# A change to a kernel

A Trainium2 kernel in raw Bass. Each change is traced through the code before it is run; then its result is given, and at the end why.

## The inputs

The reference program's inputs, by name, type and shape:

~~~text
x: float32 [64, 128, 512]
cond_512: float32 [64, 256]
L0_cond_k_aff_w: float32 [512, 256]
L0_cond_k_aff_b: float32 [512]
L0_cond_k_w: float32 [512, 512]
L0_cond_k_b: float32 [512]
L0_cond_o_aff_w: float32 [512, 256]
L0_cond_o_aff_b: float32 [512]
L0_cond_o_w: float32 [512, 512]
L0_cond_o_b: float32 [512]
L1_cond_W_dec: float32 [256, 15390]
L1_cond_b_dec: float32 [15390]
L1_cond_V: float32 [30, 512]
~~~

## The kernel

This version passes the check below. Parts that the changes do not touch are left out, as marked.

~~~python
import concourse.bass as bass
from concourse import mybir
from contextlib import ExitStack
def cond_resid_kernel(
    nc: bass.Bass,
    x: bass.AP,
    cond: bass.AP,
    k_aff_w: bass.AP,
    k_aff_b: bass.AP,
    k_w: bass.AP,
    k_b: bass.AP,
    o_aff_w: bass.AP,
    o_aff_b: bass.AP,
    o_w: bass.AP,
    o_b: bass.AP,
    W_dec: bass.AP,
    b_dec: bass.AP,
    V: bass.AP,
    out: bass.AP,
):
    f32 = mybir.dt.float32
    f32r = mybir.dt.float32r
    ALU = mybir.AluOpType
    ACT = mybir.ActivationFunctionType
    AX = mybir.AxisListType
    B, N, F = x.shape
    S = cond.shape[1]
    K = V.shape[0]
    H = 16
    D = F // H
    P = 128
    Q = 4
    T = B // Q
    KT = F // P
    ST = S // P
    TOK = Q * N
    GG = N // 8
    E = 2 * H
    KS = 9
    AS = 8
    DQ = 2
    KP = 32
    SCALE = float(D) ** -0.5
    EPS = 1e-8
    SK, DK, SO, DO = range(4)
    NPAR = 4 * KT * Q
    ctx = ExitStack()
    with ctx:
        def sb(name, shape, dt=f32):
            return ctx.enter_context(nc.sbuf_tensor(name, shape, dt))
        def sem(name):
            return ctx.enter_context(nc.semaphore(name))
        arena = sb("arena", [P, 2 * 8192 + 6 * 2048 + 3 * 2048])
        at = [0]
        def cut(n):
            at[0] += n
            return arena[:, at[0] - n:at[0]]
        k_diag = cut(8192)
        p_diag = cut(8192)
# ... lines 60 to 65 left out
        an = cut(2048)
# ... lines 67 to 103 left out
        blast = sb("blast", [P, 1])
        ct = sb("ct", [P, ST, B])
        spare = xtb[:, 2048:4096]
        dem, root, inv = (spare[:, n * 2 * KT * B:(n + 1) * 2 * KT * B].rearrange("p (w n) -> p w n", w=2)
                          for n in range(3))
        v_rep = spare[:, 3 * 2 * KT * B:3 * 2 * KT * B + F]
        sty2 = ust[:, :, :, :].rearrange("p (w f) q k -> p w (f q k)", w=2).rearrange("p w (f b) -> p w f b", b=B)
        cond_sb = kn[0:B, 0:S]
        aff_in = xtb[:, 0:2048].rearrange("p (w t s) -> p w t s", w=2, t=KT)
# ... lines 113 to 115 left out
        CI = 8
        CH = P // CI
        CC = CI * K
        NC = 8
        NX = 4
# ... lines 121 to 125 left out
        u_dram = nc.dram_tensor("u_scratch", [T, P, KT, Q, KP], f32)
        Gp = ctx.enter_context(nc.psum_tensor("Gp", [P, 4, TOK], f32))
        Wp = ctx.enter_context(nc.psum_tensor("Wp", [P, 4, TOK], f32))
        def g_bank(j):
            return Gp[:, j, :]
        def w_bank(j):
            return Wp[:, j, :]
# ... lines 133 to 145 left out
        pe_dem, dve_dem = sem("pe_dem"), sem("dve_dem")
        dve_sum, act_root, dve_newton = sem("dve_sum"), sem("act_root"), sem("dve_newton")
# ... lines 148 to 150 left out
        pe_u, act_u, pe_ut, dve_u, dve_pad = (
            sem(n) for n in ("pe_u", "act_u", "pe_ut", "dve_u", "dve_pad"))
# ... lines 153 to 159 left out
        pe_t, pe_q, pe_s, pe_v, pe_pv, pe_o, pe_z, pe_y, pe_x = (
            sem(n) for n in ("pe_t", "pe_q", "pe_s", "pe_v", "pe_pv", "pe_o", "pe_z", "pe_y", "pe_x"))
# ... lines 162 to 165 left out
        act_hi, act_xtb, act_k, act_v, act_exp, act_aq, act_ahi, act_z, act_y, act_bp = (
            sem(n) for n in ("act_hi", "act_xtb", "act_k", "act_v", "act_exp", "act_aq", "act_ahi", "act_z", "act_y", "act_bp"))
        dve_sub, dve_rsum, dve_inv, dve_prob, dve_turned = (
            sem(n) for n in ("dve_sub", "dve_rsum", "dve_inv", "dve_prob", "dve_turned"))
        dve_lo, dve_max, dve_bp, dve_alo, dve_x1, dve_kp, dve_y = (
            sem(n) for n in ("dve_lo", "dve_max", "dve_bp", "dve_alo", "dve_x1", "dve_kp", "dve_y"))
        def steps(eng, body):
            for t in range(T + 1):
                body(t, t % 3, t < T - 1, t < T, t >= 1)
        def later(t):
            return t >= 2
        def place(n):
            return n if n < NC + NX else (n - NC - NX) % NC
        def chunks_there(n):
            return sum(place(k) == place(n) for k in range(n + 1))
        def chunk_before(n):
            return max((k for k in range(n) if place(k) == place(n)), default=None)
        def u_bank(n):
            return w_bank(2 + n % 2) if n < CH else g_bank(n % 2)
        def y_by_act(t):
            return 2 if t >= T - 2 else 1
        def y_there(eng, t, b):
            if b < y_by_act(t):
                eng.wait_ge(act_y, max(t, 2 * t - T + 2) + 1 + b)
            else:
                eng.wait_ge(dve_y, min(3 * t, 2 * t + T - 2) + b + 1 - y_by_act(t))
        def lo_there(eng, t, i):
            if t == T - 2 and i < 2:
                eng.wait_ge(pool_alo, i + 1)
            else:
                eng.wait_ge(dve_alo, 4 * t + i + 1 - (2 if t >= T - 2 else 0))
        def group(a, part, col):
            return a[D * part:D * (part + 1), TOK * col:TOK * (col + 1)]
        block = ctx.enter_context(nc.Block())
        @block.sync
        def _(sp):
            sp.dma_start(cond_sb, cond[:, :]).then_inc(ld_cond, 16)
            def load_affine(w, weight, offset):
                sp.dma_start(aff_in[:, w], weight.rearrange("(t p) s -> p t s", p=P)).then_inc(ld_aff[w], 16)
                sp.dma_start(aff_b[:, w, :], offset.rearrange("(t p) -> p t", p=P),
                             allow_slow_non_contiguous=True).then_inc(ld_small[w], 16)
            load_affine(0, k_aff_w, k_aff_b)
            sp.dma_start(w_in[0], k_w.rearrange("(t p) i -> p t i", p=P)).then_inc(ld_w[0], 16)
            load_affine(1, o_aff_w, o_aff_b)
            sp.dma_start(xtok_v, x[0:Q].rearrange("q n f -> n q f")).then_inc(x_in, 16)
            for w, a in enumerate((k_b, o_b)):
                sp.dma_start(bias[:, w, :], a.rearrange("(t p) -> p t", p=P),
                             allow_slow_non_contiguous=True).then_inc(ld_bias, 16)
            def load_chunk(n):
                pair, ch = n // CH, n % CH
                if chunk_before(n) is not None:
                    sp.wait_ge(pe_u, chunk_before(n) + 1)
                src = W_dec[:, 2 * pair * P * K:2 * (pair + 1) * P * K].rearrange("(m p) (h c) -> p m h c", p=P, h=2)
                for m in range(ST):
                    sp.dma_start(wc[place(n)][:, m], src[:, m, :, ch * CC:(ch + 1) * CC]).then_inc(ld_wc[place(n)], 16)
# ... lines 221 to 228 left out
            def load_x(n):
                sp.wait_ge(pe_t, 4 * n)
                sp.dma_start(xtok_v, x[Q * n:Q * (n + 1)].rearrange("q n f -> n q f")).then_inc(x_in, 16)
            load_x(1)
            for n in range(12, 24):
                load_chunk(n)
            def store_u(it):
                sp.wait_ge(dve_u, 16 * (it // 2 + 1))
                sp.dma_start(u_dram[:, :, it, :, :].rearrange("t p q k -> p t q k"), us[it]).then_inc(st_u[it], 16)
# ... lines 238 to 242 left out
            def body(t, r, nxt, cur, prev):
# ... lines 244 to 252 left out
                if nxt:
                    sp.wait_ge(pe_s, 4 * (t + 1))
                    sp.wait_ge(dve_kp, t + 2)
                    for q in range(2):
                        p = slice(32 * q, 32 * (q + 1))
                        sp.dma_start(bds[p, q, :], kp[p, :, :, :].rearrange("p g c e -> p (g c e)"))\
                          .then_inc(k_placed, 16)
                if not prev:
                    store_u(3)
                    store_u(2)
                if t < T - 2:
                    sp.wait_ge(act_aq, 4 * (t + 1))
                    if not prev:
# ... lines 266 to 269 left out
                    for n in range(AS):
                        k, q = n // Q, n % Q
                        sp.dma_start(group(an, k, q), group(aq, q, k)).then_inc(a_moved, 16)
                if cur:
                    if prev:
                        sp.wait_ge(pe_z, t)
                    else:
# ... lines 277 to 288 left out
        def _(pool):
# ... lines 290 to 294 left out
            pool.memset(blast[:, :], 0.0).then_inc(padded, 1)
            pool.memset(v_rep, 0.0).then_inc(padded, 1)
            pool.wait_ge(padded, 3)
            pool.dma_start(wlast[:, :, 0:K], W_dec[:, F * K:(F + 1) * K].rearrange("(m p) k -> p m k", p=P))\
                .then_inc(ld_v, 16)
            pool.dma_start(bdec[:, :, :], b_dec[0:F * K].rearrange("(t p k) -> p t k", p=P, k=K)).then_inc(ld_v, 16)
            for q in range(Q):
                pool.dma_start(blast[KP * q:KP * q + K, :], b_dec[F * K:(F + 1) * K].rearrange("(k a) -> k a", a=1))\
                    .then_inc(ld_v, 16)
                pool.dma_start(v_rep[KP * q:KP * q + K, :], V[:, :]).then_inc(ld_v, 16)
            pool.memset(k_diag[:, 0:4096], 0.0).then_inc(zeroed, 1)
            pool.wait_ge(pe_w, 8)
# ... lines 307 to 309 left out
            pool.wait_ge(zeroed, 3)
            pool.wait_ge(dve_kp, 1)
            for q in range(Q):
                p = slice(32 * q, 32 * (q + 1))
                pool.dma_start(bds[p, q, :], kp[p, :, :, :].rearrange("p g c e -> p (g c e)")).then_inc(k0_placed, 16)
            def body(t, r, nxt, cur, prev):
# ... lines 316 to 321 left out
                if nxt:
                    pool.wait_ge(pe_s, 4 * (t + 1))
                    pool.wait_ge(dve_kp, t + 2)
                    for q in range(2, Q):
                        p = slice(32 * q, 32 * (q + 1))
# ... lines 327 to 354 left out
        def _(pe):
# ... lines 356 to 360 left out
            def turn_affine(w):
                pe.wait_ge(ld_aff[w], 16)
                for s in range(ST):
                    for f in range(KT):
                        last = pe.transpose((g_bank(s), w_bank(2 + s))[w][:, f * P:(f + 1) * P],
                                            aff_in[:, w, f, s * P:(s + 1) * P], ident[:, :])
                    last.then_inc(pe_aff, 1)
            def style(w):
                pe.wait_ge(act_ct, 1)
                pe.wait_ge(act_aff, 2 * w + 2)
                for f in range(KT):
                    for s in range(ST):
                        last = pe.matmul(w_bank(w)[:, f * B:(f + 1) * B], aff_t[:, w, s, f * P:(f + 1) * P],
                                         ct[:, s, :], start=(s == 0), stop=(s == ST - 1))
                last.then_inc(pe_sty, 1)
            def u_chunk(n):
                pe.wait_ge(ld_wc[place(n)], 32 * chunks_there(n))
                if n >= 2:
                    pe.wait_ge(act_u, n - 1)
                for m in range(ST):
                    for h in range(2):
                        last = pe.matmul(u_bank(n)[B * h:B * (h + 1), 0:CC], ct[:, m, :], wc[place(n)][:, m, h, :],
                                         start=(m == 0), stop=(m == ST - 1))
                last.then_inc(pe_u, 1)
            def transpose_u(pair, groups):
                pe.wait_ge(act_u, CH * (pair + 1))
                for n in groups:
                    bank = (g_bank, w_bank)[pair](n % 4)
                    if n >= 4:
                        pe.wait_ge(dve_u, 2 * (8 * pair + n - 3))
                    for k in range(4 * n, min(4 * n + 4, K)):
                        last = pe.transpose(bank[:, (k % 4) * P:(k % 4 + 1) * P],
                                            u_raw.rearrange("p (i k) -> p i k", k=K)[:, :, k], ident[:, :])
                    last.then_inc(pe_ut, 1)
            def demodulation(w, o):
                if o == 0:
                    pe.wait_ge(act_wsq, 4 * (w + 1))
                    pe.wait_ge(dve_sty, w + 1)
                for i in range(KT):
                    last = pe.matmul(w_bank(w)[:, o * B:(o + 1) * B], w_sq[w][:, i, o * P:(o + 1) * P],
                                     sty2[:, w, i, :], start=(i == 0), stop=(i == KT - 1))
                if o == KT - 1:
                    last.then_inc(pe_dem, 1)
            def project(w, tiles, bank, done, bank_free, part_ready, part_used=None):
                for i in range(KT):
                    part_ready(i)
# ... lines 407 to 416 left out
            def turn_weights(w, i):
                for o in range(KT):
                    last = pe.transpose(g_bank(i)[:, o * P:(o + 1) * P], w_in[w][:, o, i * P:(i + 1) * P],
                                        ident[:, :])
                last.then_inc(pe_w, 1)
            turn_affine(0)
            style(0)
            pe.wait_ge(ld_w[0], 16)
            for i in range(KT):
                turn_weights(0, i)
            turn_affine(1)
            style(1)
            pe.wait_ge(x_in, 16)
            for i in range(KT):
                pe.wait_ge(dve_wlo, i + 1)
# ... lines 432 to 437 left out
                def bank_free(m):
                    pe.wait_ge(dve_lo, m + 1)
                def part_ready(i):
                    if m == 0:
                        pe.wait_ge(act_hi, i + 1)
                        pe.wait_ge(dve_lo, i + 1)
# ... lines 444 to 450 left out
                for q in range(Q):
                    last = pe.matmul(g_bank(k)[D * q:D * (q + 1), :], ident[p, p], group(kn, k, q), start=True, stop=True)
            last.then_inc(pe_k0, 1)
            for n in range(6, 8):
                u_chunk(n)
            pe.wait_ge(ld_w[1], 16)
            pe.wait_ge(dve_kp, 1)
            for i in range(KT):
                turn_weights(1, i)
            for n in range(8, 12):
                u_chunk(n)
            for o in range(KT):
                demodulation(1, o)
            for n in range(12, CH):
                u_chunk(n)
            pe.wait_ge(ld_v, 16 * (2 + 2 * Q))
            pe.wait_ge(dve_sum, 2)
            for q in range(Q):
                for s in range(ST):
# ... lines 470 to 476 left out
            def body(t, r, nxt, cur, prev):
                def turn_x(n, tiles):
                    pe.wait_ge(x_in, 16 * (n + 1))
                    for i in tiles:
                        if n == 1:
                            pe.wait_ge(act_ul, 1)
                        elif n == 2:
                            pe.wait_ge(dve_u, 2 * (13 + i))
                        elif i < 3:
                            pe.wait_ge(dve_x1, 4 * (t - 1) + i + 1)
                        for q in range(Q):
                            last = pe.transpose(w_bank(i)[:, q * N:(q + 1) * N], xtok_v[:, q, i * P:(i + 1) * P],
                                                ident[:, :])
                        last.then_inc(pe_t, 1)
                if not prev:
                    turn_x(1, range(KT))
                if cur:
                    pe.wait_ge(dve_kp, t + 1)
                    if prev:
                        pe.wait_ge(k_placed, 32 * t)
# ... lines 497 to 522 left out
                def regroup(n):
                    pe.wait_ge(act_aq, 4 * (n + 1))
                    for q in range(Q):
                        p = slice(D * q, D * (q + 1))
                        for k in range(4):
                            last = pe.matmul(w_bank(q)[D * k:D * (k + 1), :], ident[p, p], group(aq, q, k),
                                             start=True, stop=True)
                        last.then_inc(pe_an, 1)
                def k_projection(*tiles):
                    def bank_free(m):
                        pe.wait_ge(act_v, 4 * t + m + 1)
                    def part_ready(i):
                        if 0 in tiles:
                            pe.wait_ge(act_hi, 4 * (t + 1) + i + 1)
                            pe.wait_ge(dve_lo, 4 * (t + 1) + i + 1)
                    project(0, tiles, w_bank, pe_q, bank_free, part_ready, pe_hilo if 3 in tiles else None)
# ... lines 539 to 555 left out
                if prev:
                    def bank_free(m):
                        if nxt:
                            pe.wait_ge(act_k, 4 * (t + 1) + m + 1)
                        elif cur:
                            pe.wait_ge(act_v, 4 * t + m + 1)
                        else:
                            pe.wait_ge(act_an, 4 + 1)
                            pe.wait_ge(dve_an, 3)
                    def part_ready(i):
                        pe.wait_ge(act_ahi, 4 * (t - 1) + i + 1)
                        lo_there(pe, t - 1, i)
                    def o_part(m, i):
                        if m == 0:
                            part_ready(i)
                        if i == 0:
                            bank_free(m)
                        for n, (a, b) in enumerate(((w_hi, hi), (w_hi, lo), (w_lo, hi))):
                            last = pe.matmul(w_bank(m), a[1][:, i, m * P:(m + 1) * P], b[:, i, :],
                                             start=(i == 0 and n == 0), stop=(i == KT - 1 and n == 2))
                        if i == KT - 1:
                            last.then_inc(pe_o, 1)
                    if nxt:
                        for m in (0, 2):
# ... lines 580 to 595 left out
                if not prev:
                    for n in range(CH + 6, 2 * CH):
                        u_chunk(n)
                    pe.wait_ge(act_k, 8)
                    transpose_u(1, range(4))
                if cur:
                    pe.wait_ge(act_v, 4 * (t + 1))
                    for j in range(4):
                        if j % 2 == 0:
                            pe.wait_ge(dve_bp, 2 * t + j // 2 + 1)
                            pe.wait_ge(act_bp, 2 * t + j // 2 + 1)
                        for g in range(4 * j, 4 * j + 4):
                            for q in range(Q):
                                last = pe.matmul(g_bank(j)[32 * q:32 * (q + 1), (g % 4) * P:(g % 4 + 1) * P],
                                                 v_v[:, g, q, :], bd_probs[:, :, g, q, :], start=True, stop=True)
                        last.then_inc(pe_pv, 1)
                if not prev:
                    transpose_u(1, range(4, 8))
                if t + 2 < T:
                    turn_x(t + 2, range(3))
                if prev:
                    z_bank = w_bank(3) if nxt else g_bank(3)
# ... lines 618 to 653 left out
                                last.then_inc(pe_y, 1)
                    if t == T - 2:
                        regroup(t)
                if t + 2 < T:
                    turn_x(t + 2, (3,))
            steps(pe, body)
        @block.scalar
        def _(act):
            act.wait_ge(pe_ct, 1)
            act.activation(ct[:, :, :].rearrange("p s b -> p (s b)"), w_bank(0)[:, 0:ST * B], ACT.Copy)\
                .then_inc(act_ct, 1)
            def affine_out(w):
                for n in range(2):
                    act.wait_ge(pe_aff, 2 * w + n + 1)
                    act.activation(aff_t[:, w, n, :], (g_bank(n), w_bank(2 + n))[w], ACT.Copy).then_inc(act_aff, 1)
            def style_out(w):
                act.wait_ge(ld_small[w], 16)
                act.wait_ge(pe_sty, w + 1)
                for f in range(KT):
                    last = act.activation(sty2[:, w, f, :], w_bank(w)[:, f * B:(f + 1) * B], ACT.Square,
                                          bias=aff_b[:, w, f:f + 1])
                last.then_inc(act_sty, 1)
            def raw_u(n):
                ch = n % CH
                act.wait_ge(pe_u, n + 1)
                if n == CH:
                    act.wait_ge(pe_ut, 8)
                act.activation(u_raw[:, ch * CC:(ch + 1) * CC], u_bank(n)[:, 0:CC], ACT.Copy)\
                    .then_inc(act_u, 1)
            def weight_hi(w, i):
                act.wait_ge(pe_w, 4 * w + i + 1)
                act.activation(w_hi[w][:, i, :], g_bank(i), ACT.Copy).then_inc(act_whi, 1)
            def weight_square(w, i):
                if w == 1:
                    act.wait_ge(pe_dem, 1)
                    act.wait_ge(dve_wlo, 4 + i + 1)
                act.activation(w_sq[w][:, i, :], g_bank(i), ACT.Square).then_inc(act_wsq, 1)
            def square_root(w):
                act.wait_ge(dve_sum, w + 1)
                act.activation(root[:, w, :], dem[:, w, :], ACT.Sqrt).then_inc(act_root, 1)
            def first_k_out(m):
                act.wait_ge(pe_q, m + 1)
                for q in range(Q):
                    n = (DK * KT + m) * Q + q
                    last = act.activation(kn_v[:, m, q, :], g_bank(m)[:, q * N:(q + 1) * N], ACT.Identity,
                                          bias=bias[:, 0, m:m + 1], scale=par[:, 0, n:n + 1])
                last.then_inc(act_k, 1)
            affine_out(0)
            style_out(0)
            for i in range(KT):
                weight_hi(0, i)
                weight_square(0, i)
            affine_out(1)
            style_out(1)
            act.wait_ge(dve_sty, 2)
            act.wait_ge(ld_bias, 32)
            for i in range(KT):
# ... lines 711 to 719 left out
            raw_u(0)
            act.wait_ge(dve_dem, 1)
            for m in range(KT):
                first_k_out(m)
                if m < 3:
                    raw_u(m + 1)
            for n in range(4, 8):
                raw_u(n)
            for i in range(KT):
                weight_hi(1, i)
            for n in range(8, 12):
                raw_u(n)
                weight_square(1, n - 8)
            raw_u(12)
            raw_u(13)
            act.wait_ge(ld_v, 16 * (2 + 2 * Q))
            act.activation(v_hi[:, :], v_rep, ACT.Copy).then_inc(act_vhi, 1)
            square_root(1)
            act.preload_act_table_set("natural_log_exp_and_others")
            for n in range(14, CH):
                raw_u(n)
            act.wait_ge(pe_ul, 1)
            act.activation(ubias[:, :], w_bank(0)[:, 0:T], ACT.Identity, bias=blast[:, :]).then_inc(act_ul, 1)
            act.wait_ge(act_ul, 1)
            def factor(t, kind, i, q):
                n = (kind * KT + i) * Q + q
                return par[:, t, n:n + 1]
            def body(t, r, nxt, cur, prev):
                def result_moved():
                    act.wait_ge(a_moved, 16 * AS * t)
                    act.wait_ge(a_moved_pool, 16 * (16 - AS) * t)
                def styled_hi(n, i):
                    act.wait_ge(pe_t, 4 * n + i + 1)
                    for q in range(Q):
                        last = act.activation(hi[:, i, q * N:(q + 1) * N], w_bank(i)[:, q * N:(q + 1) * N],
                                              ACT.Copy, scale=factor(n, SK, i, q))
                    last.then_inc(act_hi, 1)
                def x_with_bias(n, i):
                    act.wait_ge(dve_lo, 4 * n + i + 1)
                    act.activation(xtb_v[:, n % 3, i].rearrange("p q n -> p (q n)"), w_bank(i), ACT.Identity,
                                   bias=bias[:, 1, i:i + 1]).then_inc(act_xtb, 1)
                if not prev:
                    act.wait_ge(pe_q, 4)
                    for i in range(KT):
                        styled_hi(1, i)
                    act.wait_ge(dve_dem, 2)
                    act.wait_ge(dve_vlo, 1)
                    for i in range(KT):
                        x_with_bias(1, i)
                def v_out(j):
                    act.wait_ge(pe_v, 4 * t + j + 1)
                    act.activation(vt[:, 512 * j:512 * (j + 1)], w_bank(j), ACT.Copy).then_inc(act_v, 1)
                def exponential(h):
                    act.wait_ge(dve_sub, 4 * t + 2 * h + 2)
                    c = slice(1024 * h, 1024 * (h + 1))
                    act.activation(pr[:, c], pr[:, c], ACT.Exp, scale=SCALE).then_inc(act_exp, 1)
# ... lines 776 to 780 left out
                def k_out(m):
                    act.wait_ge(pe_q, 4 * (t + 1) + m + 1)
                    for q in range(Q):
                        last = act.activation(kn_v[:, m, q, :], w_bank(m)[:, q * N:(q + 1) * N], ACT.Identity,
                                              bias=bias[:, 0, m:m + 1], scale=factor(t + 1, DK, m, q))
                    last.then_inc(act_k, 1)
# ... lines 787 to 789 left out
                def attended_hi(i):
# ... lines 791 to 795 left out
                    if not nxt:
                        act.wait_ge(pe_o, 4 * (t - 1))
                    elif i < KT - 1:
                        act.wait_ge(pe_hilo, 3 * (t + 1) + i + 1)
                    else:
                        act.wait_ge(pe_q, 4 * (t + 2))
                    for q in range(Q):
                        result = an_v[:, i, q, :]
# ... lines 804 to 813 left out
                    if i == 0 and not cur:
                        act.activation(an[:, TOK * 2:TOK * 3], w_bank(2), ACT.Copy).then_inc(act_an, 1)
                if nxt:
                    if prev:
# ... lines 818 to 828 left out
                def y_out(n):
                    if n == t - 1 and cur:
                        act.wait_ge(dve_bp, 2 * (t + 1))
                    for b in range(y_by_act(n)):
                        act.wait_ge(pe_y, 4 * n + b + 1)
                        if n >= 1:
                            act.wait_ge(stored[b], 16 * n)
                        act.activation(yb_v[:, b, :], g_bank(b), ACT.Copy).then_inc(act_y, 1)
# ... lines 837 to 864 left out
                if cur:
                    if not prev:
                        act.wait_ge(cleared_p, NC + 1)
                    for h in range(2):
                        act.wait_ge(dve_turned, 2 * t + h + 1)
                        c = slice(1024 * h, 1024 * (h + 1))
                        for q in range(DQ, Q):
                            p = slice(32 * q, 32 * (q + 1))
                            last = act.activation(bdp[p, q, c], turned[p, c], ACT.Copy)
                        last.then_inc(act_bp, 1)
                    if nxt:
                        act.wait_ge(k_moved, 16 * KS * (t + 1))
                        act.wait_ge(k_moved_pool, 16 * (16 - KS) * (t + 1))
                    else:
                        act.wait_ge(pe_an, 4)
                    for j in range(4):
                        act.wait_ge(pe_pv, 4 * t + j + 1)
                        act.activation(aq_v[:, :, 16 * j:16 * (j + 1), :],
                                       g_bank(j).rearrange("p (c h n) -> p h c n", c=16, h=H), ACT.Copy)\
                            .then_inc(act_aq, 1)
                ahead = t + 2 < T
                if ahead:
                    act.wait_ge(pe_q, 4 * (t + 2))
                    if prev:
                        act.wait_ge(pe_o, 4 * t)
                    styled_hi(t + 2, 0)
                if prev:
                    act.wait_ge(pe_z, t)
                    if later(t):
                        act.wait_ge(pe_y, 4 * (t - 1))
                    z_bank = w_bank(3) if nxt else g_bank(3)
                    act.activation(z_hi[:, :], z_bank[:, 0:N], ACT.Identity, bias=ubias[:, t - 1:t]).then_inc(act_z, 1)
                if ahead:
                    styled_hi(t + 2, 1)
                    styled_hi(t + 2, 2)
                if prev and (nxt or not cur):
                    y_out(t - 1)
                if nxt and not ahead:
                    for q in range(Q):
                        act.wait_ge(pe_an, q + 1)
                        act.activation(an[:, TOK * q:TOK * (q + 1)], w_bank(q), ACT.Copy).then_inc(act_an, 1)
                if ahead:
                    if prev:
# ... lines 908 to 914 left out
        def _(dve):
# ... lines 916 to 919 left out
            pv = par[:, :, :].rearrange("p t (k f q) -> p k f t q", k=4, f=KT)
            def style_sum(w):
                dve.wait_ge(ld_small[w], 16)
                dve.wait_ge(act_sty, w + 1)
                for f in range(KT):
                    last = dve.tensor_scalar(pv[:, (SK, SO)[w], f],
                                             w_bank(w)[:, f * B:(f + 1) * B].rearrange("p (t q) -> p t q", q=Q),
                                             aff_b[:, w, f:f + 1], None, ALU.add)
                last.then_inc(dve_sty, 1)
            def weight_lo(w):
                for i in range(KT):
                    if w == 0:
                        dve.wait_ge(act_wsq, i + 1)
                    else:
                        dve.wait_ge(act_whi, 4 + i + 1)
                    dve.tensor_tensor(w_lo[w][:, i, :], g_bank(i), w_hi[w][:, i, :].bitcast(f32), ALU.subtract)\
                        .then_inc(dve_wlo, 1)
            def add_eps(w):
                dve.wait_ge(pe_dem, w + 1)
                dve.tensor_scalar(dem[:, w, :], w_bank(w)[:, 0:KT * B], EPS, None, ALU.add).then_inc(dve_sum, 1)
            def demodulate(w):
                dve.wait_ge(act_root, w + 1)
                dve.reciprocal(inv[:, w, :], root[:, w, :]).then_inc(dve_newton, 1)
                dve.wait_ge(dve_newton, 4 * w + 1)
                dve.tensor_tensor(root[:, w, :], inv[:, w, :], inv[:, w, :], ALU.mult).then_inc(dve_newton, 1)
                dve.wait_ge(dve_newton, 4 * w + 2)
                dve.tensor_tensor(root[:, w, :], root[:, w, :], dem[:, w, :], ALU.mult).then_inc(dve_newton, 1)
                dve.wait_ge(dve_newton, 4 * w + 3)
                dve.tensor_scalar(root[:, w, :], root[:, w, :], -0.5, 1.5, ALU.mult, ALU.add).then_inc(dve_newton, 1)
                dve.wait_ge(dve_newton, 4 * w + 4)
                for f in range(KT):
                    c = slice(f * B, (f + 1) * B)
                    last = dve.tensor_tensor(pv[:, (DK, DO)[w], f],
                                             inv[:, w, c].rearrange("p (t q) -> p t q", q=Q),
                                             root[:, w, c].rearrange("p (t q) -> p t q", q=Q), ALU.mult)
                last.then_inc(dve_dem, 1)
            def u_with_bias(pair):
                for n in range(8):
                    ks = min(4, K - 4 * n)
                    dve.wait_ge(pe_ut, 8 * pair + n + 1)
                    bank = (g_bank, w_bank)[pair](n % 4)
                    for h in range(2):
                        dve.tensor_tensor(us[2 * pair + h][:, :, :, 4 * n:4 * n + ks].rearrange("p t q k -> p (t q) k"),
                                          bank[:, 0:ks * P].rearrange("p (k h b) -> p h b k", h=2, b=B)[:, h],
                                          bdec[:, 2 * pair + h, 4 * n:4 * n + ks].unsqueeze(1).to_broadcast([P, B, ks]),
                                          ALU.add).then_inc(dve_u, 1)
            def pad_u(pair):
                for h in range(2):
                    dve.memset(us[2 * pair + h][:, :, :, K:KP], 0.0).then_inc(dve_pad, 1)
            style_sum(0)
            weight_lo(0)
            style_sum(1)
            for i in range(KT):
                dve.wait_ge(act_xtb, i + 1)
                for q in range(Q):
# ... lines 975 to 983 left out
            for k in range(KT):
                h = slice(4 * k, 4 * (k + 1))
                last = dve.tensor_copy(kp[:, :, :, :].rearrange("p g c (h n) -> p h (g c) n", n=2)[:, h],
                                       g_bank(k).rearrange("p (h c n) -> p h c n", h=4, n=2))
            last.then_inc(dve_kp, 1)
            weight_lo(1)
            add_eps(1)
            demodulate(1)
            dve.wait_ge(act_vhi, 1)
            dve.tensor_tensor(v_lo[:, :], v_rep, v_hi[:, :].bitcast(f32), ALU.subtract).then_inc(dve_vlo, 1)
            dve.wait_ge(dve_kp, 1)
            pad_u(0)
            dve.wait_ge(ld_v, 16 * (2 + 2 * Q))
            u_with_bias(0)
            dve.wait_ge(dve_dem, 2)
            dve.wait_ge(act_ul, 1)
            def factor(t, kind, i, q):
                n = (kind * KT + i) * Q + q
                return par[:, t, n:n + 1]
            def by_token(a):
                return a.rearrange("p (a h n) -> p a h n", h=H, n=2)
            def along_heads(a):
                return a.unsqueeze(2).to_broadcast([P, a.shape[1], H, 2])
            def body(t, r, nxt, cur, prev):
                def styled_lo(n, i):
                    dve.wait_ge(act_hi, 4 * n + i + 1)
                    for q in range(Q):
                        c = slice(q * N, (q + 1) * N)
                        last = dve.scalar_tensor_tensor(out=lo[:, i, c], in0=w_bank(i)[:, c],
                                                        scalar=factor(n, SK, i, q),
                                                        in1=hi[:, i, c].bitcast(f32),
                                                        op0=ALU.mult, op1=ALU.subtract)
                    last.then_inc(dve_lo, 1)
                def row_maxima(j):
                    dve.wait_ge(pe_s, 4 * t + j + 1)
                    dve.tensor_reduce(rmax[:, 16 * j:16 * (j + 1)],
                                      g_bank(j).rearrange("p (a h n) -> p a n h", h=H, n=2), axis=AX.X, op=ALU.max)\
                        .then_inc(dve_max, 1)
                def attended_lo(i):
                    dve.wait_ge(act_ahi, 4 * (t - 1) + i + 1)
                    for q in range(Q):
                        c = slice(q * N, (q + 1) * N)
                        last = dve.scalar_tensor_tensor(out=lo[:, i, c], in0=an_v[:, i, q, :],
                                                        scalar=factor(t - 1, SO, i, q),
                                                        in1=hi[:, i, c].bitcast(f32),
                                                        op0=ALU.mult, op1=ALU.subtract)
                    last.then_inc(dve_alo, 1)
# ... lines 1031 to 1033 left out
                if cur:
# ... lines 1035 to 1040 left out
                    elif not later(t):
                        dve.wait_ge(st_u[3], 16)
                    dve.wait_ge(dve_kp, t + 1)
                    for j in range(4):
                        dve.wait_ge(dve_max, 4 * t + j + 1)
# ... lines 1046 to 1059 left out
                    dve.tensor_tensor(rown[:, :, :], rinv[:, :, :],
                                      own[:, :].unsqueeze(1).to_broadcast([P, GG * Q, 2]), ALU.mult).then_inc(dve_inv, 1)
                    dve.wait_ge(dve_inv, 2 * t + 2)
                    for h in range(2):
                        c = slice(1024 * h, 1024 * (h + 1))
                        dve.tensor_tensor(by_token(pr[:, c]), by_token(pr[:, c]), along_heads(rown[:, 32 * h:32 * (h + 1)]),
                                          ALU.mult).then_inc(dve_prob, 1)
                def copy_kp():
                    dve.wait_ge(k_moved, 16 * KS * (t + 1))
                    dve.wait_ge(k_moved_pool, 16 * (16 - KS) * (t + 1))
                    dve.wait_ge(pe_v, 4 * (t + 1))
                    if prev:
                        dve.wait_ge(k_placed, 32 * t)
                        dve.wait_ge(k_placed_pool, 32 * t)
                    dve.tensor_copy(kp[:, :, :, :].rearrange("p g c (h n) -> p h (g c) n", n=2), kq_v).then_inc(dve_kp, 1)
                def turn(h):
                    dve.wait_ge(dve_prob, 2 * t + h + 1)
                    c = slice(1024 * h, 1024 * (h + 1))
                    dve.transpose(turned[:, c], pr[:, c]).then_inc(dve_turned, 1)
                def y_out(n):
                    if n == t - 1 and cur:
                        dve.wait_ge(act_bp, 2 * (t + 1))
                    for b in range(y_by_act(n), Q):
                        dve.wait_ge(pe_y, 4 * n + b + 1)
                        if n >= 1:
                            dve.wait_ge(stored[b], 16 * n)
                        dve.tensor_copy(yb_v[:, b, :], g_bank(b)).then_inc(dve_y, 1)
                if prev and not cur:
                    for n, q in enumerate((3, 0, 1)):
                        dve.wait_ge(pe_an, 4 + q + 1)
                        if n > 0:
                            dve.wait_ge(act_first, n)
                        dve.tensor_copy(an[:, TOK * q:TOK * (q + 1)], w_bank(q)).then_inc(dve_an, 1)
                    dve.wait_ge(act_an, 4 + 1)
                    dve.wait_ge(dve_an, 3)
# ... lines 1095 to 1107 left out
                    turn(0)
                    turn(1)
                if not prev:
                    dve.memset(p_diag[:, NC * 4 * CC:8192], 0.0).then_inc(cleared_p, 1)
                    for n in range(2 * CH - NC, 2 * CH):
                        dve.wait_ge(pe_u, n + 1)
                        dve.memset(p_diag[:, 4 * CC * place(n):4 * CC * (place(n) + 1)], 0.0).then_inc(cleared_p, 1)
                    copy_kp()
                    dve.wait_ge(cleared_p, NC + 1)
                if cur:
                    for h in range(2):
                        dve.wait_ge(dve_turned, 2 * t + h + 1)
                        c = slice(1024 * h, 1024 * (h + 1))
                        for q in range(DQ):
                            p = slice(32 * q, 32 * (q + 1))
                            last = dve.tensor_copy(bdp[p, q, c], turned[p, c])
                        last.then_inc(dve_bp, 1)
                        if prev and nxt and h == 0:
                            attended_lo(2)
                            attended_lo(3)
                if not prev:
                    dve.wait_ge(act_bp, 2)
                    dve.wait_ge(dve_bp, 2)
                    dve.wait_ge(dve_kp, 2)
                    pad_u(1)
                    u_with_bias(1)
                def first_layer(m):
                    dve.wait_ge(pe_o, 4 * (t - 1) + m + 1)
                    for q in range(Q):
                        x1 = xtb_v[:, (r + 2) % 3, m, q, :]
                        last = dve.scalar_tensor_tensor(out=x1, in0=w_bank(m)[:, q * N:(q + 1) * N],
                                                        scalar=factor(t - 1, DO, m, q), in1=x1,
                                                        op0=ALU.mult, op1=ALU.add)
                    last.then_inc(dve_x1, 1)
# ... lines 1142 to 1165 left out
_INS = ['x', 'cond_512', 'L0_cond_k_aff_w', 'L0_cond_k_aff_b', 'L0_cond_k_w', 'L0_cond_k_b', 'L0_cond_o_aff_w',
        'L0_cond_o_aff_b', 'L0_cond_o_w', 'L0_cond_o_b', 'L1_cond_W_dec', 'L1_cond_b_dec', 'L1_cond_V']
def kernel(**inputs):
# ... lines 1169 to 1174 left out
    for name in _INS:
        a = _np.ascontiguousarray(inputs[name])
        arrays[f"in_{name}_dram"] = a
        args.append(nc.dram_tensor(f"in_{name}_dram", a.shape, _mybir.dt.from_np(a.dtype), kind="ExternalInput").ap())
    shape = inputs['x'].shape
    args.append(nc.dram_tensor("out_0_dram", shape, _mybir.dt.float32, kind="ExternalOutput").ap())
# ... lines 1181 to 1184 left out
~~~

## The check

Each version is built for the chip and then run in the instruction-level simulator with its race detector on. The run must end, and the outputs must be finite and agree with the reference within bounds. A version can fail by a data race, a semaphore race, a deadlock, NaN or inf, wrong values, a read of memory that it has not written, or a refusal by the build. The simulator fills memory that was never written with NaN and refuses most reads of bytes that still belong to an earlier tile. The race detector takes semaphore waits and drains, with what follows from them, as order. Queue order serves between TensorE's matmuls and transposes, except in the row-tile case below; on another engine it does not order a compute instruction's write after an earlier compute instruction's read, whatever the distance. It also counts as data races, when nothing orders them, two engines on one PSUM bank and 32-partition quadrant, reads included; two matmuls from different row tiles of one tiling mode into one bank and quadrant; and two Pool instructions in which different Q7 cores both read or both write the same 16 partitions, the cores being counted from each operand's start partition. A wait on an engine's compute instruction covers its earlier compute instructions. Most reads of SBUF or PSUM bytes last written under another tensor's name are refused, padding included.

## Change 1, to the kernel above

~~~diff
--- before.py
+++ after.py
@@ -104,9 +104,11 @@
         blast = sb("blast", [P, 1])
         ct = sb("ct", [P, ST, B])
         spare = xtb[:, 2048:4096]
-        dem, root, inv = (spare[:, n * 2 * KT * B:(n + 1) * 2 * KT * B].rearrange("p (w n) -> p w n", w=2)
-                          for n in range(3))
-        v_rep = spare[:, 3 * 2 * KT * B:3 * 2 * KT * B + F]
+        KB = KT * B
+        dem = [spare[:, 0:KB], p_diag[:, 7680:7680 + KB]]
+        root = [spare[:, KB:2 * KB], p_diag[:, 7680 + KB:8192]]
+        inv = [spare[:, 2 * KB:3 * KB], an[:, 2048 - KB:2048]]
+        v_rep = spare[:, 1536:1536 + F]
         sty2 = ust[:, :, :, :].rearrange("p (w f) q k -> p w (f q k)", w=2).rearrange("p w (f b) -> p w f b", b=B)
         cond_sb = kn[0:B, 0:S]
         aff_in = xtb[:, 0:2048].rearrange("p (w t s) -> p w t s", w=2, t=KT)
@@ -205,8 +207,8 @@
                 sp.dma_start(aff_b[:, w, :], offset.rearrange("(t p) -> p t", p=P),
                              allow_slow_non_contiguous=True).then_inc(ld_small[w], 16)
             load_affine(0, k_aff_w, k_aff_b)
+            load_affine(1, o_aff_w, o_aff_b)
             sp.dma_start(w_in[0], k_w.rearrange("(t p) i -> p t i", p=P)).then_inc(ld_w[0], 16)
-            load_affine(1, o_aff_w, o_aff_b)
             sp.dma_start(xtok_v, x[0:Q].rearrange("q n f -> n q f")).then_inc(x_in, 16)
             for w, a in enumerate((k_b, o_b)):
                 sp.dma_start(bias[:, w, :], a.rearrange("(t p) -> p t", p=P),
@@ -420,12 +422,12 @@
                                         ident[:, :])
                 last.then_inc(pe_w, 1)
             turn_affine(0)
+            turn_affine(1)
             style(0)
+            style(1)
             pe.wait_ge(ld_w[0], 16)
             for i in range(KT):
                 turn_weights(0, i)
-            turn_affine(1)
-            style(1)
             pe.wait_ge(x_in, 16)
             for i in range(KT):
                 pe.wait_ge(dve_wlo, i + 1)
@@ -451,18 +453,17 @@
                 for q in range(Q):
                     last = pe.matmul(g_bank(k)[D * q:D * (q + 1), :], ident[p, p], group(kn, k, q), start=True, stop=True)
             last.then_inc(pe_k0, 1)
-            for n in range(6, 8):
+            for n in range(6, 9):
                 u_chunk(n)
             pe.wait_ge(ld_w[1], 16)
             pe.wait_ge(dve_kp, 1)
             for i in range(KT):
                 turn_weights(1, i)
-            for n in range(8, 12):
+            for n in range(9, 12):
                 u_chunk(n)
             for o in range(KT):
                 demodulation(1, o)
-            for n in range(12, CH):
-                u_chunk(n)
+                u_chunk(12 + o)
             pe.wait_ge(ld_v, 16 * (2 + 2 * Q))
             pe.wait_ge(dve_sum, 2)
             for q in range(Q):
@@ -597,7 +598,8 @@
                     for n in range(CH + 6, 2 * CH):
                         u_chunk(n)
                     pe.wait_ge(act_k, 8)
-                    transpose_u(1, range(4))
+                    transpose_u(1, range(8))
+                    turn_x(2, range(KT))
                 if cur:
                     pe.wait_ge(act_v, 4 * (t + 1))
                     for j in range(4):
@@ -609,9 +611,7 @@
                                 last = pe.matmul(g_bank(j)[32 * q:32 * (q + 1), (g % 4) * P:(g % 4 + 1) * P],
                                                  v_v[:, g, q, :], bd_probs[:, :, g, q, :], start=True, stop=True)
                         last.then_inc(pe_pv, 1)
-                if not prev:
-                    transpose_u(1, range(4, 8))
-                if t + 2 < T:
+                if prev and t + 2 < T:
                     turn_x(t + 2, range(3))
                 if prev:
                     z_bank = w_bank(3) if nxt else g_bank(3)
@@ -654,7 +654,7 @@
                                 last.then_inc(pe_y, 1)
                     if t == T - 2:
                         regroup(t)
-                if t + 2 < T:
+                if prev and t + 2 < T:
                     turn_x(t + 2, (3,))
             steps(pe, body)
         @block.scalar
@@ -690,7 +690,7 @@
                 act.activation(w_sq[w][:, i, :], g_bank(i), ACT.Square).then_inc(act_wsq, 1)
             def square_root(w):
                 act.wait_ge(dve_sum, w + 1)
-                act.activation(root[:, w, :], dem[:, w, :], ACT.Sqrt).then_inc(act_root, 1)
+                act.activation(root[w], dem[w], ACT.Sqrt).then_inc(act_root, 1)
             def first_k_out(m):
                 act.wait_ge(pe_q, m + 1)
                 for q in range(Q):
@@ -699,12 +699,12 @@
                                           bias=bias[:, 0, m:m + 1], scale=par[:, 0, n:n + 1])
                 last.then_inc(act_k, 1)
             affine_out(0)
+            affine_out(1)
             style_out(0)
+            style_out(1)
             for i in range(KT):
                 weight_hi(0, i)
                 weight_square(0, i)
-            affine_out(1)
-            style_out(1)
             act.wait_ge(dve_sty, 2)
             act.wait_ge(ld_bias, 32)
             for i in range(KT):
@@ -725,22 +725,26 @@
                     raw_u(m + 1)
             for n in range(4, 8):
                 raw_u(n)
+            raw_u(8)
             for i in range(KT):
                 weight_hi(1, i)
-            for n in range(8, 12):
+            raw_u(9)
+            weight_square(1, 0)
+            weight_square(1, 1)
+            raw_u(10)
+            weight_square(1, 2)
+            weight_square(1, 3)
+            for n in range(11, 14):
                 raw_u(n)
-                weight_square(1, n - 8)
-            raw_u(12)
-            raw_u(13)
             act.wait_ge(ld_v, 16 * (2 + 2 * Q))
             act.activation(v_hi[:, :], v_rep, ACT.Copy).then_inc(act_vhi, 1)
-            square_root(1)
-            act.preload_act_table_set("natural_log_exp_and_others")
             for n in range(14, CH):
                 raw_u(n)
             act.wait_ge(pe_ul, 1)
             act.activation(ubias[:, :], w_bank(0)[:, 0:T], ACT.Identity, bias=blast[:, :]).then_inc(act_ul, 1)
             act.wait_ge(act_ul, 1)
+            square_root(1)
+            act.preload_act_table_set("natural_log_exp_and_others")
             def factor(t, kind, i, q):
                 n = (kind * KT + i) * Q + q
                 return par[:, t, n:n + 1]
@@ -762,7 +766,7 @@
                     act.wait_ge(pe_q, 4)
                     for i in range(KT):
                         styled_hi(1, i)
-                    act.wait_ge(dve_dem, 2)
+                    act.wait_ge(dve_dem, 1)
                     act.wait_ge(dve_vlo, 1)
                     for i in range(KT):
                         x_with_bias(1, i)
@@ -877,16 +881,19 @@
                         act.wait_ge(k_moved_pool, 16 * (16 - KS) * (t + 1))
                     else:
                         act.wait_ge(pe_an, 4)
+                    if not prev:
+                        act.wait_ge(pe_q, 8)
+                        for i in range(3):
+                            styled_hi(2, i)
                     for j in range(4):
                         act.wait_ge(pe_pv, 4 * t + j + 1)
                         act.activation(aq_v[:, :, 16 * j:16 * (j + 1), :],
                                        g_bank(j).rearrange("p (c h n) -> p h c n", c=16, h=H), ACT.Copy)\
                             .then_inc(act_aq, 1)
                 ahead = t + 2 < T
-                if ahead:
+                if ahead and prev:
                     act.wait_ge(pe_q, 4 * (t + 2))
-                    if prev:
-                        act.wait_ge(pe_o, 4 * t)
+                    act.wait_ge(pe_o, 4 * t)
                     styled_hi(t + 2, 0)
                 if prev:
                     act.wait_ge(pe_z, t)
@@ -894,7 +901,7 @@
                         act.wait_ge(pe_y, 4 * (t - 1))
                     z_bank = w_bank(3) if nxt else g_bank(3)
                     act.activation(z_hi[:, :], z_bank[:, 0:N], ACT.Identity, bias=ubias[:, t - 1:t]).then_inc(act_z, 1)
-                if ahead:
+                if ahead and prev:
                     styled_hi(t + 2, 1)
                     styled_hi(t + 2, 2)
                 if prev and (nxt or not cur):
@@ -936,22 +943,22 @@
                         .then_inc(dve_wlo, 1)
             def add_eps(w):
                 dve.wait_ge(pe_dem, w + 1)
-                dve.tensor_scalar(dem[:, w, :], w_bank(w)[:, 0:KT * B], EPS, None, ALU.add).then_inc(dve_sum, 1)
+                dve.tensor_scalar(dem[w], w_bank(w)[:, 0:KT * B], EPS, None, ALU.add).then_inc(dve_sum, 1)
             def demodulate(w):
                 dve.wait_ge(act_root, w + 1)
-                dve.reciprocal(inv[:, w, :], root[:, w, :]).then_inc(dve_newton, 1)
+                dve.reciprocal(inv[w], root[w]).then_inc(dve_newton, 1)
                 dve.wait_ge(dve_newton, 4 * w + 1)
-                dve.tensor_tensor(root[:, w, :], inv[:, w, :], inv[:, w, :], ALU.mult).then_inc(dve_newton, 1)
+                dve.tensor_tensor(root[w], inv[w], inv[w], ALU.mult).then_inc(dve_newton, 1)
                 dve.wait_ge(dve_newton, 4 * w + 2)
-                dve.tensor_tensor(root[:, w, :], root[:, w, :], dem[:, w, :], ALU.mult).then_inc(dve_newton, 1)
+                dve.tensor_tensor(root[w], root[w], dem[w], ALU.mult).then_inc(dve_newton, 1)
                 dve.wait_ge(dve_newton, 4 * w + 3)
-                dve.tensor_scalar(root[:, w, :], root[:, w, :], -0.5, 1.5, ALU.mult, ALU.add).then_inc(dve_newton, 1)
+                dve.tensor_scalar(root[w], root[w], -0.5, 1.5, ALU.mult, ALU.add).then_inc(dve_newton, 1)
                 dve.wait_ge(dve_newton, 4 * w + 4)
                 for f in range(KT):
                     c = slice(f * B, (f + 1) * B)
                     last = dve.tensor_tensor(pv[:, (DK, DO)[w], f],
-                                             inv[:, w, c].rearrange("p (t q) -> p t q", q=Q),
-                                             root[:, w, c].rearrange("p (t q) -> p t q", q=Q), ALU.mult)
+                                             inv[w][:, c].rearrange("p (t q) -> p t q", q=Q),
+                                             root[w][:, c].rearrange("p (t q) -> p t q", q=Q), ALU.mult)
                 last.then_inc(dve_dem, 1)
             def u_with_bias(pair):
                 for n in range(8):
@@ -967,8 +974,8 @@
                 for h in range(2):
                     dve.memset(us[2 * pair + h][:, :, :, K:KP], 0.0).then_inc(dve_pad, 1)
             style_sum(0)
+            style_sum(1)
             weight_lo(0)
-            style_sum(1)
             for i in range(KT):
                 dve.wait_ge(act_xtb, i + 1)
                 for q in range(Q):
@@ -988,14 +995,12 @@
             last.then_inc(dve_kp, 1)
             weight_lo(1)
             add_eps(1)
-            demodulate(1)
             dve.wait_ge(act_vhi, 1)
             dve.tensor_tensor(v_lo[:, :], v_rep, v_hi[:, :].bitcast(f32), ALU.subtract).then_inc(dve_vlo, 1)
             dve.wait_ge(dve_kp, 1)
             pad_u(0)
             dve.wait_ge(ld_v, 16 * (2 + 2 * Q))
             u_with_bias(0)
-            dve.wait_ge(dve_dem, 2)
             dve.wait_ge(act_ul, 1)
             def factor(t, kind, i, q):
                 n = (kind * KT + i) * Q + q
@@ -1108,11 +1113,16 @@
                     turn(0)
                     turn(1)
                 if not prev:
+                    demodulate(1)
+                    dve.wait_ge(dve_dem, 2)
                     dve.memset(p_diag[:, NC * 4 * CC:8192], 0.0).then_inc(cleared_p, 1)
                     for n in range(2 * CH - NC, 2 * CH):
                         dve.wait_ge(pe_u, n + 1)
                         dve.memset(p_diag[:, 4 * CC * place(n):4 * CC * (place(n) + 1)], 0.0).then_inc(cleared_p, 1)
                     copy_kp()
+                    dve.wait_ge(dve_kp, 2)
+                    pad_u(1)
+                    u_with_bias(1)
                     dve.wait_ge(cleared_p, NC + 1)
                 if cur:
                     for h in range(2):
@@ -1125,12 +1135,6 @@
                         if prev and nxt and h == 0:
                             attended_lo(2)
                             attended_lo(3)
-                if not prev:
-                    dve.wait_ge(act_bp, 2)
-                    dve.wait_ge(dve_bp, 2)
-                    dve.wait_ge(dve_kp, 2)
-                    pad_u(1)
-                    u_with_bias(1)
                 def first_layer(m):
                     dve.wait_ge(pe_o, 4 * (t - 1) + m + 1)
                     for q in range(Q):
~~~

### Trace

1. Hunks in order.
 - `dem`, `root`, `inv` become lists. The w=1 parts move to `p_diag[:, 7680:8192]` and `an[:, 2048-KB:2048]`. `v_rep` gets a literal offset.
 - SP loads affine 1 before `w_in[0]`.
 - PE, ACT and DVE run affine and style 1 before `turn_weights(0)` and its consumers.
 - Chunk 8 moves ahead of `turn_weights(1)`; chunks 12 to 15 interleave with `demodulation(1, o)`.
 - PE at t=0 runs `transpose_u(1, range(8))` and all of `turn_x(2)` before the pv matmuls.
 - ACT runs `square_root(1)` after `act_ul`. `x_with_bias(1)` waits `dve_dem` 1. `styled_hi(2, 0..2)` goes before the `aq` copies.
 - DVE moves `demodulate(1)` into t=0 after the turns, and `pad_u(1)`, `u_with_bias(1)` before the `bdp` copies, without the waits on `act_bp` 2 and `dve_bp` 2.

2. Sizes. Sixteen heads and `group` with D=32 give F=512, KT=4, TOK=512, N=128. `aff_in` fills 2048 with 2·4·S, so S=256 and ST=2. `u_bank(n)[B*h:...]` with 128 rows gives B=64, T=16, KB=256. The old `v_rep` offset 3·2·256 is 1536, the same as the literal. `dem[1]` is 7680:7936 and `root[1]` is 7936:8192, equal in width.

3. Does 7680 hit a weight chunk? A chunk takes ST·2·CC = 32K columns, and eight take 256K; K=30 gives exactly 7680. K must be 29 to 32 for the eight groups of four. The `wc` definition is left out. The tail is cleared by `dve.memset(p_diag[:, NC * 4 * CC:8192], 0.0)`, now after `demodulate(1)` and `dve.wait_ge(dve_dem, 2)`, which covers the last root reads. ACT's read of `dem[1]` precedes `act_root` 2, which DVE awaited. Closed if K is 30.

4. Who else touches `an[:, 1792:2048]`? `u_raw` holds CH·CC = 3840 columns, 256 short of two 2048 buffers, so a buffer ending in `an` would leave just this tail. Its definition is left out. The visible writer of `an` at t=0 is the SP DMA after `act_aq` 4. That needs pv, which needs `dve_bp`, after `demodulate(1)` on DVE and its `dve_dem` wait. That order closes.

5. Is `inv[1]` and the rest written before it is read? `add_eps(1)` writes `dem[1]`, `dve_sum` reaches 2, and ACT writes `root[1]`, `act_root` 2. `reciprocal` writes `inv[1]`, `dve_newton` 5. Then 6, 7 and 8 are awaited as `4*w + 2..4`. Each same-engine dependence has its wait. All operands of `demodulate` are SBUF and legal. The consumer of DO, `first_layer`, runs at t=1 behind the wait on `dve_dem` 2.

6. `x_with_bias(1)` writes slot 1 of `xtb`, which is `spare`. The w=0 temporaries end with `dve_dem` 1. `v_rep` is read by ACT before `act_vhi` and by DVE before `dve_vlo` 1, which is awaited. Closed by those two waits.

7. Early affine 1. `turn_affine(1)` writes `w_bank(2)`, `w_bank(3)`; `style(0)` and `style(1)` use `w_bank(0)` and `w_bank(1)`. `style(1)` waits `act_aff` 4, so later chunks in w banks 2 and 3 follow the ACT reads. `turn_weights(0)` overwrites g banks 0 and 1 after `act_aff` 2. DVE reads each style bank only after `act_sty` w+1, so ACT and DVE do not collide. `demodulation` waits `dve_sty` before reuse.

8. Chunk order as counts. PE chunk 8 waits `act_u` 7; `raw_u(6)` is earlier on ACT. Chunk 10 waits 9, which `raw_u(8)` now gives before `weight_hi(1)`. Chunk 11 waits 10, from `raw_u(9)` after `weight_hi(1)`, whose transposes are issued already. Demodulation waits `act_wsq` 8; the squares need only `dve_wlo`, `pe_dem` 1 and `raw_u(10)`, and chunk 10 is issued. Chunk 12 waits 11, met by `raw_u(10)`; chunks 13, 14, 15 wait 12, 13, 14, met by `raw_u(11)` to `raw_u(13)`. No cycle. Demodulation uses `w_bank(1)` and the chunks `w_bank(2)`, `w_bank(3)`.

9. `square_root(1)` follows `act_ul`; PE needs `dve_sum` 2 for the ul matmuls, not the root. DVE waits `act_root` 2 only at t=0. No cycle. `preload_act_table_set` still follows the Sqrt.

10. PE at t=0. `transpose_u(1, 4..7)` waits `dve_u` 18 to 24, from `u_with_bias(1)`. DVE gets there after the memsets (`pe_u` up to 32, issued earlier) and `copy_kp` (`pe_v` 4, k moves). None needs pv. `turn_x(2)` tile i waits `dve_u` 2·(13+i) = 26, 28, 30, 32, the last reader of w bank i. The w banks were freed by `act_k` 8. Nothing in t=0's pv uses a w bank. ACT's `styled_hi(2, i)` waits `pe_t` 9 and up, and `pe_q` 8 for the old `hi`. Closed.

11. `turn_x(2)` needs `x_in` 48. If SP issued `load_x(2)` after `sp.wait_ge(act_aq, 4)`, a cycle would arise, since `act_aq` needs pv, now behind `turn_x(2)`. Its place is among left-out lines; its own condition, `pe_t` 8, is met by `turn_x(1)`. Open, with no visible fault.

12. Removed waits before `pad_u(1)`. Could `us[2]` or `us[3]` share `turned`, which ACT and DVE still read for `bdp`? `us` is defined in left-out lines. `act_bp` 2 and `dve_bp` 2 are exactly the release of `turned`, which is suspicious: with such sharing, ACT's copy would race with the new write. Against it, at t=1 DVE waits `st_u[3]` before the `pr` work, not before `turn`, which suggests `pr`. `dve_kp` 2, kept, follows both turns and the `kq_v` read, so it covers DVE's reads of `pr` and `kq`. ACT's exponential reads precede `dve_prob`. Undecided by printed lines, leaning to safe.

13. `u_raw` reuse: `raw_u` for the second pair still waits `pe_ut` 8. Slot 2 of `xtb` is written only after `dve_lo` 9, hence after `pe_t` 9, which PE issues behind the last u transposes. `store_u` still waits `dve_u` 32. Row groups and column tiles of the matmuls are unchanged.

14. Weighing. No printed line gives a fault. The riskiest access is the early `us[2]`, `us[3]` write, closed by `dve.wait_ge(dve_kp, 2)` if they lie in `pr` and `kq`; if in `turned`, it is a data race. Next comes the place of `load_x(2)`, a possible deadlock. The counts and relocated temporaries fit exactly, so a pass is forecast.

Verdict before the run: it passes the check (chance of passing: 66 in 100).

### Result

The version failed with a data race.

~~~text
RaceCondition: Single-core race (core 0)
WRITE(arena) without proper synchronization with prior op READ(arena) which is Activation instruction #144, but this WRITE is only synchronized with Activation instructions through #141.
Prior Instruction I-7547 : ACT Activation wait:S[dve_turned]>=1 out=[dt.float32@arena_set+2240512:[[34816, 32], [1, 1024]]] in=[dt.float32@arena_set+2250752:[[34816, 32], [1, 1024]], 0, 1, 0] func=ActivationFunctionType.Copy 
Current Instruction I-9383 : DVE Memset wait:S[dve_kp]>=2 out=[dt.float32@arena_set+22558:[[34816, 128], [32, 64], [1, 2]]] mode=Const constant=0  update:S[dve_pad]++1
~~~

## Trying a fix

Step 12 named this race. ACT I-7547 reads `turned` from column 22528 of partition 64 (2250752 - 64 x 34816); DVE I-9383 in `pad_u(1)` clears from 22558, 30 columns in. The repair must put both `bdp` copies before `pad_u(1)`, through `act_bp` 2 and `dve_bp` 2.

~~~diff
--- before.py
+++ after.py
@@ -1121,7 +1121,4 @@
                         dve.memset(p_diag[:, 4 * CC * place(n):4 * CC * (place(n) + 1)], 0.0).then_inc(cleared_p, 1)
                     copy_kp()
-                    dve.wait_ge(dve_kp, 2)
-                    pad_u(1)
-                    u_with_bias(1)
                     dve.wait_ge(cleared_p, NC + 1)
                 if cur:
@@ -1136,4 +1133,10 @@
                             attended_lo(2)
                             attended_lo(3)
+                if not prev:
+                    dve.wait_ge(act_bp, 2)
+                    dve.wait_ge(dve_bp, 2)
+                    dve.wait_ge(dve_kp, 2)
+                    pad_u(1)
+                    u_with_bias(1)
                 def first_layer(m):
                     dve.wait_ge(pe_o, 4 * (t - 1) + m + 1)
~~~

Both engines now finish reading `turned` before the second pair of u is written over it. The `bdp` copies need `dve_turned` and `cleared_p`, not pv, so PE can still wait for `dve_u` in `transpose_u(1, range(8))` and `turn_x(2)` ahead of pv without a cycle through DVE. The remaining risk is the unprinted place of `load_x(2)`: behind `act_aq` 4 it would deadlock. Other relocated scratch is less doubtful, so a pass is likelier than not. Chance of passing: 76 in 100.

The patched version passed the check.

The pass confirms the release of `turned` and that `load_x(2)` is not behind `act_aq` 4; nothing was run on a chip. The patch cures the fault and adds no order that the passing kernel lacked. It gives up the early `pad_u(1)` and `u_with_bias(1)`; the rest of the change stands. Whether `us[3]` alone could be written early was not tested.

## Why change 1 failed

Only semaphore waits and drains, with what follows from them, order two engines: the checker's rule. Before the change, `act_bp` 2 covered ACT's copies, and DVE's own copies stood ahead of the block under `dve_bp` 2; `dve_kp` 2 says nothing of either. A chip would be harmed too (not run): the Trainium skill says that engines are independent and that unsynced access is a real hazard. DVE's late copies would take u values on any schedule.

The trace in hindsight. Step 12 reached the right place and asked the right question, then leaned the wrong way. It took `dve.wait_ge(st_u[3], 16)` as a sign that the buffers lay in `pr`. That wait speaks for `us[3]` alone and says nothing of `us[2]`, which the reported memset, the first of `pad_u(1)`, clears.

The removed lines were the better evidence. `act_bp` is incremented by ACT copies that read `turned` and write `bdp`. A wait for its value 2 just before `pad_u(1)` therefore points first at those two, though it also covers ACT's earlier instructions, and writing over `turned` before the copies is wrong. The step's question named both engines' reads, but it drew a fault only for ACT's copy. It did not say that `last = dve.tensor_copy(bdp[p, q, c], turned[p, c])` now followed the writes, which gives wrong values under that sharing.

Step 14 then named `dve.wait_ge(dve_kp, 2)` as the closing line under an unproved condition. Step 3's K = 30 is borne out by the message. Step 11's possible deadlock over `turn_x(2)` did not occur: the patched version keeps that order on PE and passes.

To carry over. When a block is moved earlier and loses waits, find for each lost wait which instructions increment it and what they and that engine's earlier instructions read and write; unless other waits or drains cover those accesses or the allocation shows the buffers to be apart, treat the buffers as shared, and check the same engine's later reads as well.
